# A change to a kernel

A Trainium2 kernel in raw Bass. Each change is traced through the code before it is run; then its result is given, and at the end why.

## The inputs

The reference program's inputs, by name, type and shape:

~~~text
x: float32 [1, 512, 512]
ctx_1024: float32 [1, 8192, 512]
L0_xattn_Wq: float32 [512, 512]
L0_xattn_bq: float32 [512]
L0_xattn_Wk: float32 [512, 512]
L0_xattn_bk: float32 [512]
L0_xattn_Wv: float32 [512, 512]
L0_xattn_bv: float32 [512]
L0_xattn_Wo: float32 [512, 512]
L0_xattn_bo: float32 [512]
L0_attn_W_qkv: float32 [512, 1536]
L0_attn_qn_w: float32 [512]
L0_attn_kn_w: float32 [512]
L0_attn_W_out: float32 [512, 512]
L0_attn_b_out: float32 [512]
L0_ffn_Wr: float32 [512, 8]
L0_ffn_router_bias: float32 [8]
L0_ffn_Wg: float32 [4, 512, 256]
L0_ffn_Wu: float32 [4, 512, 256]
L0_ffn_Wd: float32 [4, 256, 512]
L0_ffn_conv_w: float32 [4, 1, 512]
L0_ffn_conv_b: float32 [512]
~~~

## The kernel

This version passes the check below. Parts that the changes do not touch are left out, as marked.

~~~python
from contextlib import ExitStack
import concourse.bass as bass
from concourse import mybir
ALU = mybir.AluOpType
ACT = mybir.ActivationFunctionType
AX = mybir.AxisListType
F32 = mybir.dt.float32
F32R = mybir.dt.float32r
P = 128
D = 512
C = D // P
T = 512
TT = T // P
KEYS = 8192
PK = 2 * P
NP = KEYS // PK
TILES = KEYS // P
SB = 16
NSB = TILES // SB
AHEAD = SB + 6
RING = 22
PB = 4
CNB = 3
HALF = T // 2
SCALE = float(D // 16) ** -0.5
LN_EPS = 1e-5
RMS_EPS = 1e-6
DEN_EPS = 1e-6
TOP_EPS = 1e-9
DH = 32
HG = P // DH
VW = P + HG
# ... lines 33 to 35 left out
LEAD = 3
SUB_LEAD = 8
PAIRED = ((NSB - 1) * SB - 2, NSB * SB - 2)
E = 8
EM = 4
HID = 256
IC = HID // P
M = EM * IC
TAPS = 4
WARM = 10
KEEP_WARM = 4
PAD = TAPS - 1
LOWEST = -3.0e38
ARENA = 184
PIECE = C * HID
PIECES = [("g", 0), ("u", 0), ("g", 1), ("u", 1), ("d", 0), ("g", 2), ("u", 2), ("d", 1), ("g", 3), ("u", 3),
          ("d", 2), ("d", 3)]
COLS = {}
NCOLS = 0
# ... lines 55 to 57 left out
ROWS = {"bo": (0, D), "kn": (D, 2 * D), "b_out": (2 * D, 3 * D), "rb": (3 * D, 3 * D + E)}
NROWS = 3 * D + E
def perceiver_block(nc, x, ctx_t, ctx_n, wq_t, wk_in, wv_t, wo_t, wqkv_in, wout_in, pieces, cols_in, rows_in, out):
    with ExitStack() as stack:
        def sb(name, shape, dt=F32, on=stack):
            return on.enter_context(nc.sbuf_tensor(name, shape, dt))
        def sem(name):
            return stack.enter_context(nc.semaphore(name))
        bank = stack.enter_context(nc.psum_tensor("bank", [P, 8, 512], F32))
# ... lines 67 to 80 left out
        def col(name, i):
            a = COLS[name] + i
            return cols[:, a:a + 1]
        def row(name):
            a, b = ROWS[name]
            return rows[:, a:b]
        def at(kib, name, shape, dt=F32):
            size = 4
            for n in shape[1:]:
                size *= n
            assert kib * 1024 + size <= ARENA * 1024
            return nc.alloc_sbuf_tensor_at(name, shape, dt, offset=base + int(kib * 1024))
        def parts(kib, name, shape):
            size = 4
            for n in shape[1:]:
                size *= n
            return at(kib, name + "_h", shape, F32R), at(kib + size / 1024, name + "_l", shape, F32R)
        xT = parts(0, "xT", [P, C, T])
        wq = parts(16, "wq", [P, C, D])
# ... lines 100 to 111 left out
        cn = [parts((112, 120, 160)[b], f"cn{b}", [P, 2, D]) for b in range(CNB)]
        ring = at(64, "ring", [P, RING, T])
        ph = [at((0, 2, 4, 176)[b], f"ph{b}", [P, T], F32R) for b in range(PB)]
        pl = [at((6, 8, 10, 178)[b], f"pl{b}", [P, T], F32R) for b in range(PB)]
        top = [at(12 + 2 * b, f"top{b}", [P, T]) for b in range(2)]
        shift_b = [at(108 + 2 * b, f"shift_b{b}", [P, T]) for b in range(2)]
        psum_keys = at(168, "psum_keys", [P, T])
        alpha_b = at(170, "alpha_b", [P, T])
        acc = xn
        small = at(175.5, "small", [P, 11 * TT])
        def stat(n, width=1):
            return small[:, n * TT:(n + width) * TT]
        block_max, run_max, shift_q, key_bias, biased_max, inv_den = (stat(n) for n in range(6))
        kvmask = at(172.5, "kvmask", [P, VW])
        lower = at(173.25, "lower", [P, E, E])
# ... lines 127 to 142 left out
        def late_stat(a, *dims):
            n = 1
            for d in dims:
                n *= d
            v = late[:, a:a + n]
            names = " ".join("abc"[:len(dims)])
            sizes = {"abc"[i]: dims[i] for i in range(len(dims))}
            return v.rearrange(f"p ({names}) -> p {names}", **sizes) if len(dims) > 1 else v
        ssq = late_stat(0, TT, 2)
        rms = late_stat(8, TT, 2)
# ... lines 153 to 229 left out
        max_done = sem("max_done")
        top_psum = sem("top_psum")
        top_step = sem("top_step")
        shift_psum = sem("shift_psum")
        shiftb_ready = sem("shiftb_ready")
        alpha_diff = sem("alpha_diff")
        alpha_ready = sem("alpha_ready")
        sub_done = sem("sub_done")
        ph_ready = sem("ph_ready")
        exp_done = sem("exp_done")
# ... lines 240 to 294 left out
        out_ready = sem("out_ready")
        def wait(eng, s, n):
            if isinstance(n, int) and n <= 0:
                return
            eng.wait_ge(s, n)
        def products_of(q):
            return (q + 1 + (q in PAIRED)) * C
        block = stack.enter_context(nc.Block())
        @block.sync
        def _(sp):
# ... lines 305 to 317 left out
            for p in range(2, NP + AHEAD // 2):
# ... lines 319 to 327 left out
                if p == NP + 5:
                    sp.wait_ge(s_done, TILES)
                    sp.dma_start(w2_raw["out"][:], wout_in).then_inc(w2_loaded["out"], 16)
                n = p - AHEAD // 2 + 2
# ... lines 332 to 335 left out
            sp.dma_start(w2_raw["v"][:], wqkv_in[2]).then_inc(w2_loaded["v"], 16)
            sp.wait_ge(exp_done, TILES)
            sp.dma_start(w2_raw["q"][:], wqkv_in[0]).then_inc(w2_loaded["q"], 16)
            sp.wait_ge(pv_done, TILES * C)
            for n in range(2):
                sp.dma_start(piece_raw[n][:], pieces[n]).then_inc(piece_loaded[n], 16)
# ... lines 342 to 349 left out
        def _(pool):
# ... lines 351 to 394 left out
            def low_w2(name, h):
                part = slice(2 * h, 2 * h + 2)
                pool.wait_ge(w2_high, 2 * W2_ORDER.index(name) + h + 1)
                pool.tensor_tensor(w2[name][1][:, part, :], w2_raw[name][:, part, :], w2[name][0][:, part, :].bitcast(F32),
                                   ALU.subtract).then_inc(w2_ready, 1)
            for p in range(NP):
                pool.wait_ge(cnh_ready, p + 1)
                pool.tensor_tensor(cn[p % CNB][1][:], raw_n[p % 2][:], cn[p % CNB][0][:].bitcast(F32),
                                   ALU.subtract).then_inc(cnl_ready, 1)
                if 3 <= p % (SB // 2) < 3 + C and p > SB // 2:
                    n, c = p // (SB // 2), p % (SB // 2) - 3
                    pool.wait_ge(alpha_ready, n)
                    pool.wait_ge(acc_added, (n - 1) * C + c + 1)
                    pool.tensor_tensor(acc[:, c, :], acc[:, c, :], alpha_b[:], ALU.mult).then_inc(acc_scaled, 1)
            pool.wait_ge(xl_ready, 2 * TT)
            for name in W2_LOW_ORDER:
                for h in range(2):
                    low_w2(name, h)
            pool.wait_ge(y_psum, TT)
            pool.memset(vs[:, :, :, P:VW], 1.0).then_inc(pads_ready, 1)
            def split_piece(n):
                pool.wait_ge(piece_loaded[n % 2], 16 * (n // 2 + 1))
                pool.tensor_copy(piece[n][0][:], piece_raw[n % 2][:]).then_inc(piece_high, 1)
                pool.wait_ge(piece_high, n + 1)
                pool.tensor_tensor(piece[n][1][:], piece_raw[n % 2][:], piece[n][0][:].bitcast(F32),
                                   ALU.subtract).then_inc(piece_ready, 1)
            pool.wait_ge(y_psum, TT)
            for n in range(0, 4):
                split_piece(n)
            pool.wait_ge(xn_ready, 3 * TT)
            for t in range(TT):
                pool.tensor_tensor(xs[:, t, :], xs[:, t, :], row("b_out"), ALU.add).then_inc(bout_added, 1)
            pool.wait_ge(v2_psum, TT)
            for n in range(4, 8):
                split_piece(n)
            pool.wait_ge(la_psum, TT)
            pool.memset(xf[:, :, 0:PAD], 0.0).then_inc(pads_ready, 1)
            for n in range(8, 10):
                split_piece(n)
            pool.wait_ge(z_psum, TT)
            for n in range(10, 12):
                split_piece(n)
        def terms_with(e, t):
            return e * TT + t + 1 + 2 * min(TT, IC * (e + 1))
        XT_BANKS = (0, 1, 2, 3)
        Q_BANKS = ((4, 5, 6, 7), (0, 1, 2, 3))
        S_BANKS = (4, 5)
        MISC = 7
        V_BANKS = (6, 7, 0, 1)
        Y_BANKS = (2, 3, 4, 5)
        X1_BANKS = (6, 7, 0, 1)
        KQV_BANKS = (2, 3, 4, 5, 6, 7)
        QT_BANKS = (0, 1)
        KV_BANKS = (2, 3, 4, 5)
        LA_BANKS = (6, 0, 2, 4)
        HEAD_BANKS = (6, 7, 0, 1)
        X2_BANKS = (4, 5, 6, 7)
        MASKS = 2 + 2 * HG + E - 1
        def p_bank(q):
            return (6, 5)[q % 2] if q >= TILES - AHEAD + 4 else 6
        @block.scalar
        def _(act):
            def std_of(n):
                t = n % TT
                act.wait_ge(var_ready, n + 1)
                act.activation(std[:, t:t + 1], var[:, t:t + 1], ACT.Sqrt).then_inc(std_ready, 1)
            def high_xT(n, banks):
                t = n % TT
                act.wait_ge(xnT_psum, n + 1 if n < TT else n + 1 - TT)
                act.copy(xT[0][:, :, t * P:(t + 1) * P],
                         bank[:, banks[t], :].rearrange("p (c t) -> p c t", c=C)).then_inc(xh_ready, 1)
            def apply_of(n):
                t = n % TT
                act.wait_ge(shift_ready, n + 1)
                act.activation(xn[:, t, :], xs[:, t, :], ACT.Identity, bias=shift[:, t:t + 1],
                               scale=rstd[:, t:t + 1]).then_inc(xn_ready, 1)
            def high_wq(e):
                act.wait_ge(wq_loaded[e], 16)
                act.copy(wq[0][:, e, :], wq_raw[:, e, :]).then_inc(wq_high, 1)
            std_of(0)
            apply_of(0)
            high_wq(0)
            std_of(1)
            apply_of(1)
            high_xT(0, XT_BANKS)
            std_of(2)
            high_xT(1, XT_BANKS)
            high_wq(1)
            apply_of(2)
# ... lines 484 to 491 left out
            def high_ct(p):
                act.wait_ge(rawt_loaded[p % 2], 16 * (p // 2 + 1))
                wait(act, s_done, 2 * p - 2)
                act.copy(ct[p % 2][0][:], raw_t[p % 2][:]).then_inc(cth_ready, 1)
            def high_cn(p):
                act.wait_ge(rawn_loaded[p % 2], 16 * (p // 2 + 1))
                if p >= CNB:
                    act.wait_ge(pv_done, products_of(2 * (p - CNB) + 1))
                if p == 0:
                    act.wait_ge(init_done, 1)
                act.copy(cn[p % CNB][0][:], raw_n[p % 2][:]).then_inc(cnh_ready, 1)
            def high_q(n):
                c, h = n % C, n // C * HALF
                act.wait_ge(q_psum, n + 1)
                act.activation(qT[0][:, c, h:h + HALF], bank[:, Q_BANKS[n // C][c], h:h + HALF], ACT.Identity,
                               bias=col("bq", c)).then_inc(qTh_ready, 1)
            act.wait_ge(cols_loaded, 16)
            for n in range(C):
                high_q(n)
            for n in range(C):
                high_q(C + n)
                if n < 2:
                    high_ct(n)
            for n in range(2 * C):
                c, h = n % C, n // C * HALF
                act.wait_ge(qk_psum, n + 1)
                act.copy(qk[0][:, c, h:h + HALF], bank[:, Q_BANKS[n // C][c], h:h + HALF]).then_inc(qkh_ready, 1)
            def keep(i):
                act.wait_ge(s_done, i + 1)
                act.copy(ring[:, i % RING, :], bank[:, S_BANKS[i % 2], :]).then_inc(kept, 1)
            def exponents(q):
                act.wait_ge(sub_done, q + 1)
                if q >= PB:
                    act.wait_ge(pv_done, products_of(q - PB))
                if q == PB - 1:
                    act.wait_ge(wvo_ready, 4)
                act.activation(ph[q % PB][:], ring[:, q % RING, :], ACT.Exp, scale=SCALE).then_inc(ph_ready, 1)
                wait(act, den_done, q if p_bank(q) == p_bank(q - 1) else q - 1)
                if p_bank(q) == S_BANKS[1]:
                    act.wait_ge(max_done, TILES)
                act.activation(bank[:, p_bank(q), :], ring[:, q % RING, :], ACT.Exp, scale=SCALE).then_inc(exp_done, 1)
            def spread_shift(n):
                act.wait_ge(shift_psum, n + 1)
                wait(act, sub_done, (n - 1) * SB)
                act.copy(shift_b[n % 2][:], bank[:, MISC, :]).then_inc(shiftb_ready, 1)
            def rescale(n):
                act.wait_ge(alpha_diff, n)
                act.activation(alpha_b[:], alpha_b[:], ACT.Exp, scale=SCALE).then_inc(alpha_ready, 1)
            def high_w2(name, h):
                part = slice(2 * h, 2 * h + 2)
                act.wait_ge(w2_loaded[name], 16)
                if name == "k":
                    act.wait_ge(s_done, TILES)
                act.copy(w2[name][0][:, part, :], w2_raw[name][:, part, :]).then_inc(w2_high, 1)
            for s in range(TILES + AHEAD):
                k = s - AHEAD
                if s % 2 == 0 and 2 <= s // 2 + 1 < NP:
                    high_ct(s // 2 + 1)
                if s % SB == 4 and s > 2 * SB and s // SB <= NSB:
                    rescale(s // SB - 1)
                if 0 <= k + LEAD < TILES:
                    exponents(k + LEAD)
                if s % SB == 2 and s > SB and s // SB <= NSB:
                    spread_shift(s // SB - 1)
                if s < TILES:
                    keep(s)
                if k % 2 == 0 and 0 <= k // 2 + 2 < NP:
                    high_cn(k // 2 + 2)
                if k in W2_HIGH:
                    high_w2(*W2_HIGH[k])
            act.wait_ge(inv_psum, 1)
            act.wait_ge(acc_scaled, (NSB - 1) * C)
            act.copy(alpha_b[:], bank[:, MISC, :]).then_inc(invb_ready, 1)
            for c in range(C):
                act.wait_ge(xn_ready, TT + c + 1)
                act.copy(onT[0][:, c, :], acc[:, c, :]).then_inc(xh_ready, 1)
            for h in range(2):
                high_w2("q", h)
            for e in range(C):
                act.wait_ge(v_psum, e + 1)
                act.activation(vT[0][:, e, :], bank[:, V_BANKS[e], :], ACT.Identity,
# ... lines 573 to 581 left out
            def root(t, s):
                act.wait_ge(ms_ready, 2 * t + s + 1)
                act.activation(rms[:, t, s:s + 1], rms[:, t, s:s + 1], ACT.Sqrt).then_inc(rms_ready, 1)
            def square_of(t, s, done):
                act.wait_ge(done, t + 1)
                wait(act, q_ssq, 2 * t + s)
                act.activation(square[:], bank[:, KQV_BANKS[(3 * t + s) % 6], :], ACT.Square,
                               accum_out=ssq[:, t, s:s + 1]).then_inc(q_ssq, 1)
                root(t, s)
            def queries(t):
                act.wait_ge(qsT_psum, t + 1)
                for c in range(C):
                    ins = act.activation(qrT[:, c, t * P:(t + 1) * P], bank[:, QT_BANKS[t % 2], c * P:(c + 1) * P],
                                         ACT.Relu, scale=col("qn", c))
                ins.then_inc(qrT_ready, 1)
# ... lines 597 to 612 left out
            def whole_xT(t):
                act.wait_ge(xl_ready, 4 * TT + t + 1)
                act.copy(xf[:, :, PAD + t * P:PAD + (t + 1) * P],
                         bank[:, X2_BANKS[t], :].rearrange("p (c t) -> p c t", c=C)).then_inc(xf_ready, 1)
# ... lines 617 to 631 left out
            def high_hid(m):
                act.wait_ge(hid_full_ready, m + 1)
                wait(act, down_psum, (m - 2) * TT)
                act.copy(hid[m % 3][0][:], hid_full[m % 2][:]).then_inc(hidh_ready, 1)
            for m in range(M):
                act.wait_ge(g_psum, m + 1)
                wait(act, hid_full_ready, m - 1)
                act.activation(act_g[m % 2][:], bank[:, m % 2, :], ACT.Silu).then_inc(silu_ready, 1)
                if m >= 1:
# ... lines 641 to 646 left out
                if 2 <= m < 2 + TT:
                    t = m - 2
                    act.wait_ge(cw_ready, 1)
                    wait(act, xs_added, 2 * (t - 1))
                    act.activation(relu_x[:, t % 2, :], xn[:, t, :], ACT.Relu, scale=cw[:, t, 7:8]).then_inc(relu_ready, 1)
            high_hid(M - 1)
        @block.vector
        def _(dve):
            lnc = [0]
            def ln_chain(ins):
                ins.then_inc(ln_step, 1)
                lnc[0] += 1
                dve.wait_ge(ln_step, lnc[0])
            def ln_stats(n):
                t = n % TT
                ln_chain(dve.bn_stats(stats[:, t, :], xs[:, t, :]))
                ln_chain(dve.bn_aggr(mv[:, t, :], stats[:, t, :]))
                dve.tensor_scalar(var[:, t:t + 1], mv[:, t, 1:2], LN_EPS, None, ALU.add).then_inc(var_ready, 1)
            def ln_scale(n):
                t = n % TT
                dve.wait_ge(std_ready, n + 1)
                ln_chain(dve.reciprocal(rstd[:, t:t + 1], std[:, t:t + 1]))
                dve.tensor_scalar(shift[:, t:t + 1], mv[:, t, 0:1], rstd[:, t:t + 1], -1.0, ALU.mult,
                                  ALU.mult).then_inc(shift_ready, 1)
            def low_xT(n, banks):
                t = n % TT
                dve.wait_ge(xh_ready, n + 1)
                dve.tensor_tensor(xT[1][:, :, t * P:(t + 1) * P],
                                  bank[:, banks[t], :].rearrange("p (c t) -> p c t", c=C),
                                  xT[0][:, :, t * P:(t + 1) * P].bitcast(F32), ALU.subtract).then_inc(xl_ready, 1)
            def first_stats(t):
                dve.wait_ge(x_loaded[t], 16)
                ln_stats(t)
# ... lines 680 to 691 left out
            def low_ct(p):
                dve.wait_ge(cth_ready, p + 1)
                dve.tensor_tensor(ct[p % 2][1][:], raw_t[p % 2][:], ct[p % 2][0][:].bitcast(F32),
                                  ALU.subtract).then_inc(ctl_ready, 1)
            dve.wait_ge(cols_loaded, 16)
            def low_q(n):
                c, h = n % C, n // C * HALF
                dve.wait_ge(qTh_ready, n + 1)
                dve.tensor_scalar(qb[:, c, h:h + HALF], bank[:, Q_BANKS[n // C][c], h:h + HALF], col("bq", c),
                                  col("bk", c), ALU.add, ALU.mult).then_inc(qb_step, 1)
                dve.scalar_tensor_tensor(out=qT[1][:, c, h:h + HALF], in0=bank[:, Q_BANKS[n // C][c], h:h + HALF],
                                         scalar=col("bq", c), in1=qT[0][:, c, h:h + HALF].bitcast(F32), op0=ALU.add,
                                         op1=ALU.subtract).then_inc(qTl_ready, 1)
            def low_qk(n):
                c, h = n % C, n // C * HALF
                dve.wait_ge(qkh_ready, n + 1)
                dve.tensor_tensor(qk[1][:, c, h:h + HALF], bank[:, Q_BANKS[n // C][c], h:h + HALF],
                                  qk[0][:, c, h:h + HALF].bitcast(F32), ALU.subtract).then_inc(qkl_ready, 1)
            for n in range(C):
                low_q(n)
            for n in range(C):
                low_q(C + n)
                if n < 2:
                    low_ct(n)
            low_qk(0)
            dve.wait_ge(qb_step, 2 * C)
            dve.tensor_tensor(qb[:, 0:2, :], qb[:, 0:2, :], qb[:, 2:4, :], ALU.add).then_inc(qb_step, 1)
            low_qk(1)
            dve.wait_ge(qb_step, 2 * C + 1)
            dve.tensor_tensor(qb[:, 0, :], qb[:, 0, :], qb[:, 1, :], ALU.add).then_inc(qb_step, 1)
            for n in range(2, 2 * C):
                low_qk(n)
            dve.wait_ge(keyb_psum, 1)
            dve.tensor_copy(key_bias[:], bank[:, MISC, 0:TT]).then_inc(init_done, 1)
            dve.memset(run_max[:], LOWEST).then_inc(init_done, 1)
            dve.wait_ge(init_done, 2)
            def low_on(c):
                dve.wait_ge(xh_ready, TT + c + 1)
                dve.tensor_tensor(onT[1][:, c, :], acc[:, c, :], onT[0][:, c, :].bitcast(F32),
                                  ALU.subtract).then_inc(xl_ready, 1)
            def peak(i):
                n, first = i // SB, i % SB == 0
                dve.wait_ge(kept, i + 1)
                if first:
                    dve.tensor_copy(top[n % 2][:], bank[:, S_BANKS[i % 2], :]).then_inc(max_done, 1)
                else:
                    dve.wait_ge(max_done, i)
                    dve.tensor_tensor(top[n % 2][:], top[n % 2][:], bank[:, S_BANKS[i % 2], :],
                                      ALU.max).then_inc(max_done, 1)
            def new_shift(n):
                dve.wait_ge(top_psum, n + 1)
                dve.reduce_max(block_max[:], bank[:, MISC, :].rearrange("p (t k) -> p t k", t=TT),
                               AX.X).then_inc(top_step, 1)
                dve.wait_ge(top_step, 4 * n + 1)
                dve.tensor_tensor(biased_max[:], block_max[:], key_bias[:], ALU.add).then_inc(top_step, 1)
                dve.wait_ge(top_step, 4 * n + 2)
                dve.tensor_tensor(run_max[:], run_max[:], biased_max[:], ALU.max).then_inc(top_step, 1)
                dve.wait_ge(top_step, 4 * n + 3)
                wait(dve, shift_psum, n)
                dve.tensor_tensor(shift_q[:], run_max[:], key_bias[:], ALU.subtract).then_inc(top_step, 1)
            def shrink(n):
                dve.wait_ge(shiftb_ready, n + 1)
                wait(dve, acc_scaled, (n - 1) * C)
                dve.tensor_tensor(alpha_b[:], shift_b[(n - 1) % 2][:], shift_b[n % 2][:],
                                  ALU.subtract).then_inc(alpha_diff, 1)
            def lower_by_shift(q):
                dve.wait_ge(shiftb_ready, q // SB + 1)
                dve.wait_ge(kept, q + 1)
                dve.tensor_tensor(ring[:, q % RING, :], ring[:, q % RING, :], shift_b[q // SB % 2][:],
                                  ALU.subtract).then_inc(sub_done, 1)
            def low_p(q):
                dve.wait_ge(exp_done, q + 1)
                dve.wait_ge(ph_ready, q + 1)
                if q >= PB:
                    dve.wait_ge(pv_done, products_of(q - PB))
                dve.tensor_tensor(pl[q % PB][:], bank[:, p_bank(q), :], ph[q % PB][:].bitcast(F32),
                                  ALU.subtract).then_inc(pl_ready, 1)
            def add_den(q):
                n = q // SB
                if q == 0:
                    dve.tensor_copy(psum_keys[:], bank[:, p_bank(q), :]).then_inc(den_done, 1)
                    return
                dve.wait_ge(den_done, q)
                if q % SB == 0:
                    dve.wait_ge(alpha_ready, n)
                    dve.tensor_tensor(psum_keys[:], psum_keys[:], alpha_b[:], ALU.mult).then_inc(den_step, 1)
                    dve.wait_ge(den_step, n)
                dve.tensor_tensor(psum_keys[:], psum_keys[:], bank[:, p_bank(q), :], ALU.add).then_inc(den_done, 1)
            def add_acc(n, c):
                last = (n + 1) * SB - 1
                if last - 1 in PAIRED:
                    dve.wait_ge(pv_done, (last - 1) * C + 2 * (c + 1))
                else:
                    dve.wait_ge(pv_done, last * C + c + 1)
                if n == 0:
                    dve.tensor_copy(acc[:, c, :], bank[:, c, :]).then_inc(acc_added, 1)
                else:
                    dve.wait_ge(acc_scaled, (n - 1) * C + c + 1)
                    dve.tensor_tensor(acc[:, c, :], acc[:, c, :], bank[:, c, :], ALU.add).then_inc(acc_added, 1)
            def lowered_by(k):
                n = (k + LEAD) // SB
                if n != NSB - 2 or k + LEAD < 0:
                    return min(k + LEAD + 1, TILES)
                twice = n * SB + 2 * (k + LEAD - n * SB) + 2
                return min((n + 1) * SB, max(k + LEAD + 1, min(k + SUB_LEAD, twice)))
            lowered = 0
            for s in range(TILES + AHEAD - LEAD + 1):
                k = s - AHEAD
                if k > 0 and k % SB == 0:
                    for c in range(C):
                        add_acc(k // SB - 1, c)
                while lowered < lowered_by(k):
                    lower_by_shift(lowered)
                    lowered += 1
                if 0 <= k + LEAD - 1 < TILES:
                    low_p(k + LEAD - 1)
                    add_den(k + LEAD - 1)
                if s % 2 == 0 and 2 <= s // 2 + 1 < NP:
                    low_ct(s // 2 + 1)
                if s % SB == 0 and s > 0 and s // SB <= NSB:
                    new_shift(s // SB - 1)
                if s % SB == 3 and s > 2 * SB and s // SB <= NSB:
                    shrink(s // SB - 1)
                if s < TILES:
                    peak(s)
            dve.wait_ge(den_psum, 1)
            dve.reciprocal(inv_den[:], bank[:, MISC, 0:TT]).then_inc(inv_ready, 1)
            for c in range(C):
                add_acc(NSB - 1, c)
                if c == 0:
                    dve.wait_ge(invb_ready, 1)
                dve.wait_ge(acc_added, (NSB - 1) * C + c + 1)
                dve.tensor_tensor(acc[:, c, :], acc[:, c, :], alpha_b[:], ALU.mult).then_inc(xn_ready, 1)
                if c > 0:
                    low_on(c - 1)
            low_on(C - 1)
            for e in range(C):
                dve.wait_ge(vTh_ready, e + 1)
                dve.scalar_tensor_tensor(out=vT[1][:, e, :], in0=bank[:, V_BANKS[e], :],
                                         scalar=col("bv", e), in1=vT[0][:, e, :].bitcast(F32), op0=ALU.add,
                                         op1=ALU.subtract).then_inc(vTl_ready, 1)
            dve.wait_ge(bo_added, TT)
            for t in range(TT):
                dve.wait_ge(y_psum, t + 1)
                dve.tensor_tensor(xs[:, t, :], xs[:, t, :], bank[:, Y_BANKS[t], :], ALU.add).then_inc(x1_ready, 1)
                if t == 2:
                    low_xT(2 * TT, X1_BANKS)
                dve.wait_ge(x1_ready, t + 1)
                ln_stats(TT + t)
                ln_scale(TT + t)
            low_xT(2 * TT + 1, X1_BANKS)
            def over_rms(t, s):
                n = 2 * t + s
                dve.wait_ge(q_ssq, n + 1)
                dve.tensor_scalar(rms[:, t, s:s + 1], ssq[:, t, s:s + 1], 1.0 / D, RMS_EPS, ALU.mult,
                                  ALU.add).then_inc(ms_ready, 1)
                dve.wait_ge(rms_ready, n + 1)
                dve.reciprocal(rrms[:, t, s:s + 1], rms[:, t, s:s + 1]).then_inc(rrms_ready, 1)
            for t in range(TT):
                over_rms(t, 0)
                dve.wait_ge(rrms_ready, 2 * t + 1)
# ... lines 853 to 863 left out
            for t in range(TT):
# ... lines 865 to 871 left out
                for b in range(2):
                    ins = dve.tensor_tensor(
                        heads[:, t, b * 2 * P:(b + 1) * 2 * P].rearrange("p (g h e) -> p g h e", g=2, h=HG),
                        la[:, b, :, 0:P].rearrange("p g (h e) -> p g h e", h=HG),
                        rnorm[:, t, 2 * b:2 * b + 2, :].unsqueeze(3).to_broadcast([P, 2, HG, DH]), ALU.mult)
                ins.then_inc(heads_ready, 1)
                if 1 <= t < TT - 1:
                    low_xT(3 * TT + t - 1, HEAD_BANKS)
            for t in range(TT):
# ... lines 881 to 885 left out
                if t < 2:
                    low_xT(3 * TT + 2 + t, HEAD_BANKS)
                else:
                    low_xT(4 * TT + 2 * (t - 2), X2_BANKS)
                ln_scale(2 * TT + t)
# ... lines 891 to 894 left out
            def route(ins):
                ins.then_inc(route_step, 1)
                rc[0] += 1
                dve.wait_ge(route_step, rc[0])
            def router():
# ... lines 900 to 903 left out
                dve.wait_ge(sig_ready, 1)
                route(dve.tensor_tensor(biased[:], sig[:], row("rb").unsqueeze(1).to_broadcast([P, TT, E]), ALU.add))
                for t in range(TT):
                    mine = biased[:, t, :].unsqueeze(2).to_broadcast([P, E, E])
                    others = biased[:, t, :].unsqueeze(1).to_broadcast([P, E, E])
                    dve.tensor_tensor(above[:, t], others, mine, ALU.is_gt)
                    ins = dve.tensor_tensor(tied[:, t], others, mine, ALU.is_equal)
                route(ins)
                route(dve.tensor_tensor(tied[:], tied[:], lower[:].unsqueeze(1).to_broadcast([P, TT, E, E]), ALU.mult))
                route(dve.tensor_tensor(above[:], above[:], tied[:], ALU.add))
                route(dve.reduce_sum(rank[:], above[:], AX.X))
# ... lines 915 to 917 left out
                route(dve.reciprocal(grec[:], gsum[:]))
                dve.tensor_tensor(cw[:], gate[:], grec[:].unsqueeze(2).to_broadcast([P, TT, E]), ALU.mult).then_inc(cw_ready, 1)
                dve.wait_ge(cw_ready, 1)
                route(dve.tensor_tensor(cw_id[:], cw[:, :, 4], cw[:, :, 6], ALU.add))
            def experts(m):
                dve.wait_ge(silu_ready, m + 1)
                dve.wait_ge(u_psum, m + 1)
                wait(dve, hid_ready, m - 1)
                dve.tensor_tensor(hid_full[m % 2][:], act_g[m % 2][:], bank[:, 2 + m % 2, :], ALU.mult).then_inc(hid_full_ready, 1)
            def low_hid(m):
                dve.wait_ge(hidh_ready, m + 1)
                dve.tensor_tensor(hid[m % 3][1][:], hid_full[m % 2][:], hid[m % 3][0][:].bitcast(F32),
                                  ALU.subtract).then_inc(hid_ready, 1)
            terms = [0]
            last_term = [0] * TT
            def add_term(t, in0, scalar):
                wait(dve, xs_added, last_term[t])
                if scalar is None:
                    ins = dve.tensor_tensor(xs[:, t, :], xs[:, t, :], in0, ALU.add)
                else:
                    ins = dve.scalar_tensor_tensor(out=xs[:, t, :], in0=in0, scalar=scalar, in1=xs[:, t, :],
                                                   op0=ALU.mult, op1=ALU.add)
                ins.then_inc(xs_added, 1)
                terms[0] += 1
                last_term[t] = terms[0]
            def add_expert(e):
                for t in range(TT):
                    dve.wait_ge(down_psum, (e * IC + IC - 1) * TT + t + 1)
                    add_term(t, bank[:, 4 + t, :], cw[:, t, e:e + 1])
            convc = [0]
            def conv_chain(ins):
                ins.then_inc(conv_step, 1)
                convc[0] += 1
                dve.wait_ge(conv_step, convc[0])
            dve.wait_ge(pads_ready, 2)
            dve.wait_ge(xf_ready, TT)
            for m in range(M):
                if m >= 4 and m % IC == 0:
                    add_expert(m // IC - 2)
                experts(m)
# ... lines 958 to 966 left out
                if 2 <= m < 2 + C:
                    c = m - 2
                    def tap(j):
                        return cols[:, COLS["conv_w"] + c * TAPS + j:COLS["conv_w"] + c * TAPS + j + 1]
                    conv_chain(dve.tensor_scalar(conv[:, c, :], xf[:, c, 0:T], tap(0), col("conv_b", c), ALU.mult, ALU.add))
                    for j in range(1, TAPS):
# ... lines 973 to 982 left out
            for t in range(TT):
                dve.wait_ge(down_psum, (M - 1) * TT + t + 1)
                wait(dve, xs_added, last_term[t])
                dve.scalar_tensor_tensor(out=xs[:, t, :], in0=bank[:, 4 + t, :], scalar=cw[:, t, EM - 1:EM],
                                         in1=xs[:, t, :], op0=ALU.mult, op1=ALU.add).then_inc(out_ready, 1)
        @block.tensor
        def _(pe):
            def transpose_tile(src, t, dst):
                for c in range(C):
                    ins = pe.transpose(bank[:, dst, c * P:(c + 1) * P], src[:, t, c * P:(c + 1) * P], ident[:])
                return ins
            def project(dst, lhs, rhs, starts=True, stops=True, cols=slice(0, 512), rows=slice(0, P)):
                n = len(lhs)
                for c in range(n):
                    (a_h, a_l), (b_h, b_l) = lhs[c], rhs[c]
                    for k, (a, b) in enumerate(((a_h, b_h), (a_h, b_l), (a_l, b_h))):
                        ins = pe.matmul(bank[rows, dst, cols], a, b, start=(starts and c == 0 and k == 0),
                                        stop=(stops and c == n - 1 and k == 2))
                return ins
            def cut(w, c, a, b):
                return w[0][:, c, a:b], w[1][:, c, a:b]
            pe.wait_ge(ident_ready, 2)
            def warm(products):
                for n in range(products):
                    pe.matmul(bank[:, 7, 0:P], ident[:], ident[:], start=True, stop=True)
            warm(WARM)
            def transpose_x(t):
                pe.wait_ge(xn_ready, t + 1)
                transpose_tile(xn, t, XT_BANKS[t]).then_inc(xnT_psum, 1)
            def q_half(h, e):
                pe.wait_ge(xl_ready, 2 * (h + 1))
                pe.wait_ge(wq_ready, e + 1)
                part = slice(h * HALF, (h + 1) * HALF)
                project(Q_BANKS[h][e], [cut(wq, e, c * P, (c + 1) * P) for c in range(C)],
                        [cut(xT, c, part.start, part.stop) for c in range(C)], cols=part).then_inc(q_psum, 1)
            transpose_x(0)
            warm(KEEP_WARM)
            transpose_x(1)
            warm(KEEP_WARM)
            q_half(0, 0)
            transpose_x(2)
            q_half(0, 1)
            transpose_x(3)
            q_half(0, 2)
            q_half(0, 3)
            for e in range(C):
                q_half(1, e)
            pe.wait_ge(wk_ready, 1)
            for h in range(2):
                pe.wait_ge(qTl_ready, (h + 1) * C)
                part = slice(h * HALF, (h + 1) * HALF)
                for c in range(C):
                    project(Q_BANKS[h][c], [cut(wk, e, c * P, (c + 1) * P) for e in range(C)],
                            [cut(qT, e, part.start, part.stop) for e in range(C)], cols=part).then_inc(qk_psum, 1)
            def scores(i):
                j = i % 2
                pe.wait_ge(ctl_ready, i // 2 + 1)
                if i < 2:
                    pe.wait_ge(qkl_ready, C + 1)
                wait(pe, max_done, i - 1)
                dst = S_BANKS[j]
                for c in range(C):
                    if i == 0 and c > 0:
                        pe.wait_ge(qkl_ready, C + c + 1)
                    keys = slice(j * P, (j + 1) * P)
                    pe.matmul(bank[:, dst, :], ct[i // 2 % 2][0][:, c, keys], qk[0][:, c, :], start=(c == 0), stop=False)
                    pe.matmul(bank[:, dst, :], ct[i // 2 % 2][0][:, c, keys], qk[1][:, c, :], start=False, stop=False)
                    ins = pe.matmul(bank[:, dst, :], ct[i // 2 % 2][1][:, c, keys], qk[0][:, c, :], start=False,
                                    stop=(c == C - 1))
                ins.then_inc(s_done, 1)
            def weighted(q, c):
                first, final = q % SB == 0, q % SB == SB - 1
                keys = cn[q // 2 % CNB]
                d = slice(c * P, (c + 1) * P)
                pe.matmul(bank[:, c, :], keys[0][:, q % 2, d], ph[q % PB][:], start=first, stop=False)
                pe.matmul(bank[:, c, :], keys[0][:, q % 2, d], pl[q % PB][:], start=False, stop=False)
                return pe.matmul(bank[:, c, :], keys[1][:, q % 2, d], ph[q % PB][:], start=False, stop=final)
            def values(q):
                pe.wait_ge(cnl_ready, q // 2 + 1)
                pe.wait_ge(pl_ready, q + 1)
                for c in range(C):
                    if q % SB == 0 and q > 0:
                        pe.wait_ge(acc_added, (q // SB - 1) * C + c + 1)
                    ins = weighted(q, c)
                    ins.then_inc(pv_done, 1)
            def transpose_top(n):
                pe.wait_ge(max_done, (n + 1) * SB)
                if n == 0:
                    pe.wait_ge(init_done, 1)
                else:
                    pe.wait_ge(shiftb_ready, n)
                transpose_tile(top[n % 2][:].unsqueeze(1), 0, MISC).then_inc(top_psum, 1)
            def transpose_shift(n):
                pe.wait_ge(top_step, 4 * (n + 1))
                for t in range(TT):
                    ins = pe.transpose(bank[:, MISC, t * P:(t + 1) * P], shift_q[:, t:t + 1].to_broadcast([P, P]), ident[:])
                ins.then_inc(shift_psum, 1)
            def paired(q, c):
                weighted(q, c).then_inc(pv_done, 1)
                weighted(q + 1, c).then_inc(pv_done, 1)
            for s in range(TILES + AHEAD - 2):
                k = s - AHEAD
                if s < TILES:
                    scores(s)
                if s == 0:
                    pe.wait_ge(qb_step, 2 * C + 2)
                    pe.wait_ge(ones_ready, 1)
                    for n in range(TT):
                        ins = pe.matmul(bank[:, MISC, n:n + 1], qb[:, 0, n * P:(n + 1) * P], ones[:], start=True, stop=True)
                    ins.then_inc(keyb_psum, 1)
                if s % SB == 0 and s > 0 and s // SB <= NSB:
                    transpose_top(s // SB - 1)
                if s % SB == 2 and s > SB and s // SB <= NSB:
                    transpose_shift(s // SB - 1)
                if k in PAIRED:
                    pe.wait_ge(cnl_ready, k // 2 + 1)
                    pe.wait_ge(pl_ready, k + 2)
                    for c in range(C):
                        paired(k, c)
                elif k >= 0 and k - 1 not in PAIRED:
                    values(k)
            pe.wait_ge(cnl_ready, NP)
            pe.wait_ge(pl_ready, TILES)
            for c in range(C):
                weighted(TILES - 2, c).then_inc(pv_done, 1)
                if c == 1:
                    pe.wait_ge(inv_ready, 1)
                    for t in range(TT):
                        ins = pe.transpose(bank[:, MISC, t * P:(t + 1) * P], inv_den[:, t:t + 1].to_broadcast([P, P]), ident[:])
                    ins.then_inc(inv_psum, 1)
                weighted(TILES - 1, c).then_inc(pv_done, 1)
                if c == 0:
                    pe.wait_ge(den_done, TILES)
                    pe.wait_ge(shiftb_ready, NSB)
                    for t in range(TT):
                        ins = pe.matmul(bank[:, MISC, t:t + 1], psum_keys[:, t * P:(t + 1) * P], ones[:], start=True, stop=True)
                    ins.then_inc(den_psum, 1)
            for c in range(C):
                pe.wait_ge(xl_ready, TT + c + 1)
                for e in range(C):
                    if c == 0 and V_BANKS[e] == MISC:
                        pe.wait_ge(invb_ready, 1)
                    if c == 0 and V_BANKS[e] < C:
                        pe.wait_ge(acc_added, (NSB - 1) * C + V_BANKS[e] + 1)
                    ins = project(V_BANKS[e], [cut(wv, c, e * P, (e + 1) * P)], [cut(onT, c, 0, T)], starts=(c == 0),
                                  stops=(c == C - 1))
                    if c == C - 1:
                        ins.then_inc(v_psum, 1)
            def transpose_x1(t):
                pe.wait_ge(xn_ready, 2 * TT + t + 1)
                transpose_tile(xn, t, X1_BANKS[t]).then_inc(xnT_psum, 1)
            def sum_out(t, e):
                return project(Y_BANKS[t], [cut(vT, e, t * P, (t + 1) * P)], [cut(wo, e, 0, D)], starts=(e == 0),
                               stops=(e == C - 1))
            pe.wait_ge(acc_added, NSB * C)
            pe.wait_ge(vTl_ready, 1)
            for t in range(TT):
                sum_out(t, 0)
            for t in range(TT):
                for e in range(1, C):
                    if t == 0:
                        pe.wait_ge(vTl_ready, e + 1)
                    ins = sum_out(t, e)
                    if t == TT - 2 and e == 1:
                        transpose_x1(0)
                ins.then_inc(y_psum, 1)
            transpose_x1(1)
            def transpose_q(t):
                pe.wait_ge(qs_ready, t + 1)
                wait(pe, qrT_ready, t - 1)
                for c in range(C):
                    ins = pe.transpose(bank[:, QT_BANKS[t % 2], c * P:(c + 1) * P], qs[:, t, c * P:(c + 1) * P], ident[:])
                ins.then_inc(qsT_psum, 1)
# ... lines 1156 to 1186 left out
            def linear(t):
                pe.wait_ge(qrT_ready, TT)
                for c in range(C):
                    if t == 0:
                        pe.wait_ge(kv_ready, c + 1)
                    ins = pe.matmul(bank[:, LA_BANKS[t] + c // 2, c % 2 * VW:(c % 2 + 1) * VW],
                                    qrT[:, c, t * P:(t + 1) * P], kv[:, c, :], start=True, stop=True)
                ins.then_inc(la_psum, 1)
            for t in range(TT - 1):
                linear(t)
            def transpose_heads(t):
                pe.wait_ge(heads_ready, t + 1)
                transpose_tile(heads, t, HEAD_BANKS[t]).then_inc(xnT_psum, 1)
            def transpose_x2(t):
                pe.wait_ge(xn_ready, 3 * TT + t + 1)
                transpose_tile(xn, t, X2_BANKS[t]).then_inc(xnT_psum, 1)
# ... lines 1203 to 1215 left out
            def route():
                pe.wait_ge(xf_ready, 1)
                pe.wait_ge(xl_ready, 5 * TT)
                pe.wait_ge(wr_ready, 1)
                for c in range(C):
                    both = wr[:, c].rearrange("p s e -> p (s e)")
                    pe.matmul(bank[0:2 * E, 4, :], both, xT[0][:, c, :], start=(c == 0), stop=False)
                    ins = pe.matmul(bank[0:2 * E, 4, :], both, xT[1][:, c, :], start=False, stop=(c == C - 1))
                ins.then_inc(route_psum, 1)
            def expert(kind, e, chunks):
                return [w[:].rearrange("p (c n) -> p c n", c=chunks) for w in piece[order[kind, e]]]
            def gates(m, part=slice(0, T)):
                e, i = m // IC, m % IC
                pe.wait_ge(xl_ready, 4 * TT + part.stop // P)
                pe.wait_ge(piece_ready, order["g", e] + 1)
                wait(pe, silu_ready, m - 1)
                ins = project(m % 2, [cut(expert("g", e, C), c, i * P, (i + 1) * P) for c in range(C)],
                              [cut(xT, c, part.start, part.stop) for c in range(C)], cols=part)
                if part.stop == T:
                    ins.then_inc(g_psum, 1)
            def values(m, part=slice(0, T)):
                e, i = m // IC, m % IC
                pe.wait_ge(piece_ready, order["u", e] + 1)
                wait(pe, hid_full_ready, m - 1)
                ins = project(2 + m % 2, [cut(expert("u", e, C), c, i * P, (i + 1) * P) for c in range(C)],
                              [cut(xT, c, part.start, part.stop) for c in range(C)], cols=part)
                if part.stop == T:
                    ins.then_inc(u_psum, 1)
            def down(m):
# ... lines 1245 to 1250 left out
                for t in range(TT):
                    if e > 0 and i == 0:
                        pe.wait_ge(xs_added, terms_with(e - 1, t))
                    project(4 + t, [tuple(h[:, t * P:(t + 1) * P] for h in hid[m % 3])],
# ... lines 1255 to 1288 left out
def kernel(x, ctx_1024, L0_xattn_Wq, L0_xattn_bq, L0_xattn_Wk, L0_xattn_bk, L0_xattn_Wv, L0_xattn_bv, L0_xattn_Wo,
# ... lines 1290 to 1294 left out
    def on_partitions(w):
        w = np.asarray(w)
        return np.ascontiguousarray(w.reshape(-1, P, w.shape[-1]).transpose(1, 0, 2))
    def column(v):
        return np.asarray(v).reshape(-1, P).T
    ctx = np.asarray(ctx_1024)[0].reshape(NP, 2, P, C, P)
    wqkv = np.asarray(L0_attn_W_qkv)
# ... lines 1302 to 1322 left out
    args = {name: nc.dram_tensor(name, a.shape, mybir.dt.from_np(a.dtype), kind="ExternalInput").ap()
            for name, a in arrays.items()}
    out = nc.dram_tensor("out", (TT, P, D), F32, kind="ExternalOutput").ap()
    perceiver_block(nc, **args, out=out)
    result = run_bass_kernel_spmd(nc, [arrays], core_ids=[0])
    return result.results[0]["out"].reshape(1, T, D)
~~~

## The check

Each version is built for the chip and then run in the instruction-level simulator with its race detector on. The run must end, and the outputs must be finite and agree with the reference within bounds. A version can fail by a data race, a semaphore race, a deadlock, NaN or inf, wrong values, a read of memory that it has not written, or a refusal by the build. The simulator fills memory that was never written with NaN and refuses most reads of bytes that still belong to an earlier tile.

## Change 1, to the kernel above

~~~diff
--- before.py
+++ after.py
@@ -440,6 +440,7 @@
         Q_BANKS = ((4, 5, 6, 7), (0, 1, 2, 3))
         S_BANKS = (4, 5)
         MISC = 7
+        TOP_BANK = S_BANKS[1]
         V_BANKS = (6, 7, 0, 1)
         Y_BANKS = (2, 3, 4, 5)
         X1_BANKS = (6, 7, 0, 1)
@@ -529,6 +530,7 @@
                 wait(act, den_done, q if p_bank(q) == p_bank(q - 1) else q - 1)
                 if p_bank(q) == S_BANKS[1]:
                     act.wait_ge(max_done, TILES)
+                    act.wait_ge(top_step, 4 * (NSB - 1) + 1)
                 act.activation(bank[:, p_bank(q), :], ring[:, q % RING, :], ACT.Exp, scale=SCALE).then_inc(exp_done, 1)
             def spread_shift(n):
                 act.wait_ge(shift_psum, n + 1)
@@ -740,7 +742,7 @@
                                       ALU.max).then_inc(max_done, 1)
             def new_shift(n):
                 dve.wait_ge(top_psum, n + 1)
-                dve.reduce_max(block_max[:], bank[:, MISC, :].rearrange("p (t k) -> p t k", t=TT),
+                dve.reduce_max(block_max[:], bank[:, TOP_BANK, :].rearrange("p (t k) -> p t k", t=TT),
                                AX.X).then_inc(top_step, 1)
                 dve.wait_ge(top_step, 4 * n + 1)
                 dve.tensor_tensor(biased_max[:], block_max[:], key_bias[:], ALU.add).then_inc(top_step, 1)
@@ -757,7 +759,7 @@
             def lower_by_shift(q):
                 dve.wait_ge(shiftb_ready, q // SB + 1)
                 dve.wait_ge(kept, q + 1)
-                dve.tensor_tensor(ring[:, q % RING, :], ring[:, q % RING, :], shift_b[q // SB % 2][:],
+                dve.tensor_tensor(ring[:, q % RING, :], ring[:, q % RING, :], bank[:, MISC, :],
                                   ALU.subtract).then_inc(sub_done, 1)
             def low_p(q):
                 dve.wait_ge(exp_done, q + 1)
@@ -791,7 +793,7 @@
             def lowered_by(k):
                 n = (k + LEAD) // SB
                 if n != NSB - 2 or k + LEAD < 0:
-                    return min(k + LEAD + 1, TILES)
+                    return min(k + LEAD + 2, (n + 1) * SB, TILES) if k + LEAD >= 0 else 0
                 twice = n * SB + 2 * (k + LEAD - n * SB) + 2
                 return min((n + 1) * SB, max(k + LEAD + 1, min(k + SUB_LEAD, twice)))
             lowered = 0
@@ -803,13 +805,13 @@
                 while lowered < lowered_by(k):
                     lower_by_shift(lowered)
                     lowered += 1
+                if s % SB == 0 and s > 0 and s // SB <= NSB:
+                    new_shift(s // SB - 1)
                 if 0 <= k + LEAD - 1 < TILES:
                     low_p(k + LEAD - 1)
                     add_den(k + LEAD - 1)
                 if s % 2 == 0 and 2 <= s // 2 + 1 < NP:
                     low_ct(s // 2 + 1)
-                if s % SB == 0 and s > 0 and s // SB <= NSB:
-                    new_shift(s // SB - 1)
                 if s % SB == 3 and s > 2 * SB and s // SB <= NSB:
                     shrink(s // SB - 1)
                 if s < TILES:
@@ -1041,6 +1043,8 @@
                     pe.wait_ge(qkl_ready, C + 1)
                 wait(pe, max_done, i - 1)
                 dst = S_BANKS[j]
+                if i % SB == 1 and i > SB:
+                    pe.wait_ge(top_step, 4 * (i // SB - 1) + 1)
                 for c in range(C):
                     if i == 0 and c > 0:
                         pe.wait_ge(qkl_ready, C + c + 1)
@@ -1067,13 +1071,12 @@
                     ins.then_inc(pv_done, 1)
             def transpose_top(n):
                 pe.wait_ge(max_done, (n + 1) * SB)
+                transpose_tile(top[n % 2][:].unsqueeze(1), 0, TOP_BANK).then_inc(top_psum, 1)
+            def transpose_shift(n):
+                pe.wait_ge(top_step, 4 * (n + 1))
                 if n == 0:
                     pe.wait_ge(init_done, 1)
-                else:
-                    pe.wait_ge(shiftb_ready, n)
-                transpose_tile(top[n % 2][:].unsqueeze(1), 0, MISC).then_inc(top_psum, 1)
-            def transpose_shift(n):
-                pe.wait_ge(top_step, 4 * (n + 1))
+                wait(pe, sub_done, n * SB)
                 for t in range(TT):
                     ins = pe.transpose(bank[:, MISC, t * P:(t + 1) * P], shift_q[:, t:t + 1].to_broadcast([P, P]), ident[:])
                 ins.then_inc(shift_psum, 1)
~~~

### Trace

1. The hunks in order.
 - `TOP_BANK = S_BANKS[1]`: a new name for bank 5.
 - `exponents`: one more wait, `top_step >= 4 * (NSB - 1) + 1` = 13, before an ACT write to bank 5.
 - `new_shift`: `reduce_max` reads bank 5 instead of bank 7.
 - `lower_by_shift`: the second operand is `bank[:, MISC, :]` (bank 7) instead of `shift_b`.
 - `lowered_by`: outside block 2, one tile further ahead, capped at the block's end, and 0 while `k + LEAD` is negative.
 - DVE loop: `new_shift` moves ahead of `low_p`, `add_den` and `low_ct`.
 - `scores`: a wait on `top_step` for i = 17, 33, 49.
 - `transpose_top`: writes bank 5 and loses its `init_done` and `shiftb_ready` waits. `transpose_shift`: gains `init_done` for n = 0 and `wait(pe, sub_done, n * SB)`.

2. Constants: KEYS 8192, so TILES = 64, NSB = 4, SB = 16, AHEAD = 22, LEAD = 3. `TOP_BANK` stands in the enclosing function before the DVE and PE bodies, so their closures see it.

3. Bank 5 before `transpose_top(n)`. PE runs it at s = 16(n+1), after `scores(s)`, which writes bank 4 because s is even. The last user of bank 5 is tile s-1: `keep(s-1)` reads it on ACT, then `peak(s-1)` waits `kept` and reads it on DVE. `pe.wait_ge(max_done, (n + 1) * SB)` is 16 for n = 0, exactly `peak(15)`, and ACT's read comes before that through `kept`. Both readers are finished. The score group has closed with `stop` at c = 3, so the transposes break no open accumulation.

4. Bank 5 after it. Could `scores(17)` overwrite the transposed top before `reduce_max` reads it? `max_done >= 16` alone would allow that. The new wait gives `top_step >= 1` for i = 17, 5 for i = 33, 9 for i = 49. Each `new_shift` raises `top_step` four times, `reduce_max` first, so these are the reduces of n = 0, 1, 2. Only DVE increments it. Covered.

5. The fourth top, n = 3, has no later scores. The next writer is ACT: `p_bank(q)` is 5 for odd q from 46, first q = 47. It waits `max_done` 64 and `top_step` 13, the reduce of n = 3. That reduce itself waited `top_psum` 4, so the PE write is also ordered before ACT. Later odd q rely on `den_done` q-1 as before. This line covers a new pair on bank 5, which the wait for `den_done` 46 (DVE s = 65, after the reduce at s = 64) covers too.

6. Bank 7 as a long-lived operand. `lower_by_shift(q)` waits `shiftb_ready >= q // SB + 1`. `spread_shift(n)` on ACT raises that after its own read of bank 7, after `shift_psum`. So DVE reads a completed shift and does not overlap ACT's read, which the Trainium skill counts as a collision even for two readers. Could DVE still be reading block n-1 when PE writes shift n? `sub_done` 16, 32, 48 for n = 1, 2, 3 closes that, provided no tile of a later block raised `sub_done` early: the block n shift is not ready until PE writes it, so tiles of block n cannot have been lowered. ACT's read of shift n-1 precedes those subtractions. For n = 0, the key-bias read of bank 7 is ordered by `init_done` 1.

7. Values seen: does each tile get its own block's shift? The cap `(n + 1) * SB` keeps each trip inside its block. At s = 19, `k + LEAD` = 0 gives 2; at s = 33 it is 14 and gives 16; at s = 34 it is 15 and gives min(17, 16) = 16; at s = 35 it is 16 and gives 18. The last is 62, giving 64; beyond that, min with TILES holds. The numbers are the same fp32 values that `shift_b` received.

8. Deadlock, shift n = 1. PE at s = 34 needs `top_step` 8 and `sub_done` 16. DVE issues `new_shift(1)` at s = 32, and tile 15 at s = 33 before its `low_p`. Tile 15 needs only `shiftb_ready` 1 and `kept` 16. `scores(34)` needs `max_done` 33, from DVE s = 32. ACT at s = 34 runs `exponents(15)`, then `spread_shift(1)`, then `keep(34)`; DVE's `peak(34)` comes later. No cycle.

9. n = 2. PE s = 50 needs `sub_done` 32; at s = 49 `k + LEAD` = 30 gives 32. At s = 51 the block 2 branch yields max(33, min(37, 34)) = 34, with `shiftb_ready` 3 from ACT s = 50. Fine.

10. n = 3. At DVE s = 64, k = 42: min(48, max(46, min(50, 60))) = 48, so `sub_done` reaches 48 before PE s = 66 needs it. `new_shift(3)` needs `top_psum` 4 from PE s = 64; PE's preceding `values(41)` needs `pl_ready` 42, produced at DVE s = 61. ACT s = 66 runs `exponents(47)`: `sub_done` 48, `top_step` 13 and `den_done` 46 (DVE s = 65) are all reachable without tile 48. `spread_shift(3)` follows, and DVE s = 67 lowers 48 and 49. No cycle.

11. The moved `new_shift`. At s = 16, 32, 48 it waits for PE's transposed top; PE's preceding values at s = 31 is q = 9, whose `pl_ready` came from DVE s = 29. `scores(32)` needs `ctl_ready` 17, produced at DVE s = 30. `scores(33)` waits only for the reduce, now earlier. `wait(dve, shift_psum, n)` needs the prior shift, long done.

12. `shift_b` still feeds `shrink`. Could `spread_shift(2)` overwrite `shift_b[0]` before `shrink(1)` reads it? Its `shift_psum` 3 follows `top_step` 12, from DVE s = 48, after `shrink(1)` at s = 35. Ordered. `top[n % 2]` is rewritten only after `top_psum` was met in `new_shift(n)`.

13. Legality and the tail. The subtraction has one SBUF and one PSUM input and an SBUF output, 512 fp32 in one bank; the skill limits VectorE to one PSUM tensor input. At the end PE writes bank 7 after `den_done` 64; every exponent waited its `sub_done`, so no subtraction still reads it. Ring reads one tile earlier wait `kept`, and that tile was kept 18 steps earlier.

14. Weighing: no fault found. The riskiest new access is DVE's repeated read of bank 7 against the next shift transpose, closed by `wait(pe, sub_done, n * SB)`; next is ACT's write to bank 5, covered by `top_step` 13 and by `den_done` 46. The omitted lines are not judged. The forecast is a pass.

Verdict before the run: it passes the check (chance of passing: 91 in 100).

### Result

The version passed the check. It also gave the right result on a Trainium2 chip.

## Why change 1 passed

A near version deadlocked:

~~~text
DeadlockException: Deadlock detected!
simulate(): machine quiescent with 17 timeline(s) still parked — deadlock:
  Core 0: DVE is stuck at I-2569 (EventSemaphore, just before kernel.py:762): shiftb_ready (Sem169) is 4 and must be >= 5. Everything found on this core that adds to it has run; ACT I-1211 (TensorCopy, kernel.py:538) is the last in program order.
  Core 0: PE is stuck at I-5097 (Matmult, kernel.py:1061): pl_ready (Sem175) is 63 and must be >= 64. DVE I-2577 (TensorTensor, kernel.py:769) would add 1, but comes 5 instructions after I-2569, where DVE is stuck.
[cut]
~~~

From that version to this one:

~~~diff
--- before.py
+++ after.py
@@ -794,5 +794,5 @@
                 n = (k + LEAD) // SB
                 if n != NSB - 2 or k + LEAD < 0:
-                    return min(k + LEAD + 2, (n + 1) * SB) if k + LEAD >= 0 else 0
+                    return min(k + LEAD + 2, (n + 1) * SB, TILES) if k + LEAD >= 0 else 0
                 twice = n * SB + 2 * (k + LEAD - n * SB) + 2
                 return min((n + 1) * SB, max(k + LEAD + 1, min(k + SUB_LEAD, twice)))
~~~

`lower_by_shift` now reads bank 7 directly, so each tile must be lowered while bank 7 holds its own block's shift; as before, no tile may be requested beyond the last. Early reads of a later block are stopped by `dve.wait_ge(shiftb_ready, q // SB + 1)` and the cap `(n + 1) * SB`. The next bank 7 write is held by `wait(pe, sub_done, n * SB)`.

The easiest place to break is the tail. The DVE loop's last trip is s = 83, k = 61, so `k + LEAD` is 64 and n is 4. Without `TILES`, the near version returns min(66, 80) = 66 and calls `lower_by_shift(64)`. That call waits for `shiftb_ready >= 5`, but `spread_shift` runs only for n = 0 to 3. The message shows this: DVE I-2569 finds 4, and ACT I-1211 is the last adder. The same trip's `low_p(63)` comes after the `while` loop, so `pl_ready` stays at 63 and PE, at `pe.wait_ge(pl_ready, TILES)`, stops too.

With `TILES`, the result is min(66, 80, 64) = 64. `lowered` is already 64, so nothing is issued and `low_p(63)` runs. The deciding rule comes from the code and the message: a wait cannot ask for more increments than its producer issues.

The trace in hindsight. The forecast was right. Step 7 decided the tail with "min with TILES holds", though it did not compute the last trip, where `k + LEAD` is 64, or the fifth shift that would be awaited. Steps 4 to 6 order the reuse of banks 5 and 7, and steps 8 to 10 follow the new waits without a cycle; the passing run agrees.

Step 3 is false for n = 3: "PE runs it at s = 16(n+1), after `scores(s)`". At s = 64, `if s < TILES` skips the scores, and the last one is tile 63. Its `max_done` 64 argument still holds. The chip result was right as well. No step rested on left-out lines.

To carry over. When a change makes a loop work further ahead, compute its bound on the very last trip: a cap at the end of the current block does not protect once the block index passes the last block, and the extra item may wait for a signal that nobody sends.
